# A change to a kernel

A Trainium2 kernel in raw Bass. Each change is traced through the code before it is run; then its result is given, and at the end why.

## The inputs

From the reference program:

~~~python
kernel_name = 'mk_adj_seq_d4_adj_r2_502f45'
~~~

The reference program's inputs, by name, type and shape:

~~~text
x: float32 [32, 256, 256]
adj: float32 [32, 256, 256]
L0_gnn_Wq: float32 [256, 256]
L0_gnn_bq: float32 [256]
L0_gnn_Wk: float32 [256, 256]
L0_gnn_bk: float32 [256]
L0_gnn_Wv: float32 [256, 256]
L0_gnn_bv: float32 [256]
L0_gnn_Wo: float32 [256, 256]
L0_gnn_bo: float32 [256]
L0_gnn_gamma: float32 [256]
L0_gnn_beta: float32 [256]
L1_gnn_W_q: float32 [256, 256]
L1_gnn_b_q: float32 [256]
L1_gnn_W_k: float32 [256, 256]
L1_gnn_b_k: float32 [256]
L1_gnn_W_v: float32 [256, 256]
L1_gnn_b_v: float32 [256]
L1_gnn_w_g: float32 [512]
L1_gnn_b_g: float32 []
L2_gnn_W_fc: float32 [256, 256]
L2_gnn_b_fc: float32 [256]
L2_gnn_w_q: float32 [256, 1]
L2_gnn_b_q: float32 [1]
L2_gnn_w_k: float32 [256, 1]
L2_gnn_b_k: float32 [1]
L3_gnn_Wq: float32 [256, 256]
L3_gnn_bq: float32 [256]
L3_gnn_Wk: float32 [256, 256]
L3_gnn_bk: float32 [256]
L3_gnn_Wv: float32 [256, 256]
L3_gnn_bv: float32 [256]
L3_gnn_Wo: float32 [256, 256]
L3_gnn_bo: float32 [256]
L3_gnn_gamma: float32 [256]
L3_gnn_beta: float32 [256]
~~~

## The kernel

This version passes the check below. Parts that the changes do not touch are left out, as marked.

~~~python
from contextlib import ExitStack
import concourse.bass as bass
from concourse import mybir
F32 = mybir.dt.float32
F32R = mybir.dt.float32r
BF16 = mybir.dt.bfloat16
ALU = mybir.AluOpType
ACT = mybir.ActivationFunctionType
AX_X = mybir.AxisListType.X
P = 128
LAYERS = 4
MHA_LAYERS = (0, 1, 3)
LN_LAYERS = (0, 3)
WT_LAYERS = (1, 3)
GAT = 2
GROUP = 8
RING = 8
LN_EPS = 1e-5
LOG_EPS = 1e-9
ADJ_MIN = 1e-8
MASKED = -1e30
NEG_BIG = -1e9
SLOPE = 0.01
K_LO, K_HI, Q_HI, Q_LO = range(4)
WEIGHTS = ("q0", "k0", "v0", "q1", "k1", "v1", "fc", "q3", "k3", "v3")
ROWS = ("v0", "v1", "v3", "o0", "o3")
class Item:
    def __init__(self, k, group, layer, slot, before):
        self.k, self.group, self.l, self.slot = k, group, layer, slot
        self.batch = group * GROUP + slot
        self.mha, self.ln = layer in MHA_LAYERS, layer in LN_LAYERS
        self.mi = sum(i.mha for i in before)
        self.li = sum(i.ln for i in before)
        self.gi = sum(i.l == GAT for i in before)
        self.i0 = sum(i.l == 0 for i in before)
        self.i1 = sum(i.l == 1 for i in before)
        self.wi = sum(i.l in WT_LAYERS for i in before)
        self.ar = sum(i.l in (0, GAT) for i in before)
        self.ac = sum(i.mha for i in before)
def all_items(batches):
    items = []
    for group in range(batches // GROUP):
        for layer in range(LAYERS):
            for slot in range(GROUP):
                items.append(Item(len(items), group, layer, slot, items))
    return items
MHA_PLAN = (("T", -1, 60, 1, 0), ("Q", 0, 61, 1, 0), ("P", 1, 62, 1, 0), ("V", 2, 63, 1, 0),
            ("S", 4, 10, 2, 2), ("M", 8, 20, 1, 0), ("E", 9, 10, 2, 2), ("A", 12, 30, 4, 1),
            ("N", 14, 40, 2, 2), ("F", 18, 50, 2, 1), ("H", 19, 55, 1, 0))
LN_PLAN = (("B", 20, 15, 1, 0), ("Z", 21, 80, 1, 0), ("Y", 22, 85, 1, 0))
GAT_PLAN = (("T", -1, 60, 1, 0), ("G", 1, 61, 2, 0), ("J", 4, 65, 1, 0), ("K", 5, 66, 1, 0), ("L", 6, 67, 1, 0),
            ("X", 9, 68, 1, 0), ("W", 10, 69, 1, 0), ("C", 13, 71, 1, 0))
def schedule(items):
    at = []
    def put(tick, place, stage, item, c=0):
        at.append((tick, place, item.k, stage, item, c))
    for i in items:
        start = 4 * i.k
        for stage, tick, place, n, step in (MHA_PLAN if i.mha else GAT_PLAN) + (LN_PLAN if i.ln else ()):
            for c in range(n):
                put(start + tick + c * step, place, stage, i, c)
        if i.l == 0:
            put(start - 6, 1, "LX", i)
        if i.l in (0, GAT):
            put(start - 4, 2, "LR", i)
            put(start + 1, 90, "PR", i)
        if i.mha:
            put(start + 1, 3, "LC", i)
            put(start + 5, 90, "PC", i)
        if i.l == LAYERS - 1:
            put(start + 24, 0, "OUT", i)
    for n in range(1, len(WEIGHTS)):
        put(max(n - 4, -1), 95, "I", items[0], n)
    at.sort(key=lambda x: x[:3] + (x[5],))
    return [(stage, item, c) for _, _, _, stage, item, c in at]
GX_STAGES = {"T": "x", "Q": "q", "P": "k", "V": "v", "M": "m", "K": "kb", "W": "pt", "C": "av"}
def gnn_stack(nc, x, adj, adj_t, w, out):
    B, N, D = x.shape
    H, DH = 8, D // 8
    T = N // P
    C = D // P
    G = P // DH
    SCALE = 1.0 / float(DH) ** 0.5
    CH = C * T
    assert N == 2 * P and D == 2 * P
    items = all_items(B)
    order = schedule(items)
    mha = [i for i in items if i.mha]
    gats = [i for i in items if i.l == GAT]
    items_l0 = [i for i in items if i.l == 0]
    gx_use, gx_list, sc_use, sc_list, ring_use = {}, [], {}, [], {}
    def plan_gx(what, i):
        gx_use[what, i.k] = len(gx_list)
        gx_list.append((what, i))
    for stage, i, c in order:
        if stage in GX_STAGES:
            plan_gx(GX_STAGES[stage], i)
            if stage == "P" and i.l == 1:
                plan_gx("ca", i)
        elif stage == "F" and c == 0:
            plan_gx("f", i)
        elif stage == "G":
            plan_gx(f"fp{c}", i)
        if stage in ("S", "E"):
            sc_use[stage, i.k, c] = len(sc_list)
            sc_list.append((stage, i, c))
        if stage == "E":
            for t in range(T):
                ring_use[i.k, T * c + t] = len(ring_use)
        elif stage == "L":
            ring_use[i.k, 0] = len(ring_use)
    with ExitStack() as ctx:
        def sb(name, shape, dt=F32):
            return ctx.enter_context(nc.sbuf_tensor(name, shape, dt))
        def sem(name):
            return ctx.enter_context(nc.semaphore(name))
        def sbs(name, n, shape, dt=F32):
            return [sb(f"{name}{j}", shape, dt) for j in range(n)]
        def sems(name, n):
            return [sem(f"{name}{j}") for j in range(n)]
        gx = [ctx.enter_context(nc.psum_tensor(f"gx{j}", [P, 512], F32)) for j in range(2)]
        od = [ctx.enter_context(nc.psum_tensor(f"od{j}", [P, 512], F32)) for j in range(C)]
        sc = ctx.enter_context(nc.psum_tensor("sc", [P, G, T * N], F32))
        w_hi = {n: sb(f"wh_{n}", [P, C, D + 2 * (n == "fc")], F32R) for n in WEIGHTS}
        w_lo = {n: sb(f"wl_{n}", [P, C, D + 2 * (n == "fc")], F32R) for n in WEIGHTS}
        w_o = {l: sb(f"wo{l}", [P, C, D]) for l in LN_LAYERS}
        w_ca = sb("w_ca", [P, C, 2])
        ca_hi, ca_lo = sb("ca_hi", [P, C, 2], F32R), sb("ca_lo", [P, C, 2], F32R)
        cr_hi, cr_lo = sb("cr_hi", [P, C, P], F32R), sb("cr_lo", [P, C, P], F32R)
        b_col = {n: sb(f"bc_{n}", [P, C]) for n in ("q0", "k0", "q1", "k1", "q3", "k3")}
        ln_row = {n: sb(f"lr_{n}", [P, D]) for n in ("g0", "g3", "e0", "e3")}
        fc_row = sb("fc_row", [P, D + 2])
        b_qk2 = sb("b_qk2", [P, 2])
        bg_row = sb("bg_row", [P, 2])
        eps_col = sb("eps_col", [P, 1])
        log_eps_col = sb("log_eps_col", [P, 1])
        row_sel = sb("row_sel", [P, 1])
        bias_rows = sb("bias_rows", [P, len(ROWS), D], F32R)
        ident = sb("ident", [P, P])
        ident_b = sb("ident_b", [P, P], BF16)
        ones_r = sb("ones_r", [P, P], F32R)
        ones = ones_r[:].bitcast(F32)
        xs = sb("xs", [P, GROUP, T, D])
        xt_hi = sbs("xt_hi", 2, [P, C, N], F32R)
        xt_lo = sbs("xt_lo", 2, [P, C, N], F32R)
        qk = sbs("qk", 4, [P, 4, C, N], F32R)
        vf = sbs("vf", 4, [P, T, D + 2])
        ring = sb("ring", [P, RING, G, N])
        negm = sbs("negm", 2, [P, C, T, G])
        negp = sbs("negp", 2, [P, C * T, P])
# ... lines 151 to 153 left out
        rden = sbs("rden", C, [P, N])
        o_t = sbs("o_t", 2, [P, C, N])
        bn6 = sbs("bn6", 2, [P, T, 6])
        mv = sbs("mv", 2, [P, T, 2])
# ... lines 158 to 167 left out
        r2 = sbs("r2", 2, [P, T])
        flat = ring[:].rearrange("p r g n -> p (r g n)")
        row_raw = flat[0:2, 0:len(ROWS) * D].rearrange("p (r d) -> p r d", r=len(ROWS))
        row_hi = flat[0:2, 1280:1280 + len(ROWS) * D].rearrange("p (r d) -> p r d", r=len(ROWS))
        w_qk2 = flat[:, 2560:2560 + 2 * D].rearrange("p (j d) -> p j d", j=2)
        junk = flat[:, 3072:3072 + D]
        staged = {n: flat[:, 3328 + 516 * j:3328 + 516 * (j + 1)].rearrange("p (c d) -> p c d", c=C) for j, n in enumerate(WEIGHTS[:-1])}
        staged[WEIGHTS[-1]] = xs[:, GROUP - 1]
        w_raw = [sem(f"w_raw{n}") for n in range(len(WEIGHTS))]
        w_plain, w_first = sem("w_plain"), sem("w_first")
        w_hi_set, w_lo_set = sem("w_hi_set"), sem("w_lo_set")
        consts_set, cols_set = sem("consts_set"), sem("cols_set")
        rows_set, fc_set, cw_set = sem("rows_set"), sem("fc_set"), sem("cw_set")
        gx_full = sems("gx_full", 2)
        s_full, e_full, av_done = sem("s_full"), sem("e_full"), sem("av_done")
        x_loaded, stored = sems("x_loaded", GROUP), sems("stored", GROUP)
        adjr_loaded, adjc_loaded = sems("adjr_loaded", 3), sems("adjc_loaded", 3)
# ... lines 185 to 188 left out
        m_hi_set, m_lo_set = sem("m_hi_set"), sem("m_lo_set")
        exped, weighted = sem("exped"), sem("weighted")
        rden_set, o_set = sem("rden_set"), sem("o_set")
        f_set, stats_set, mv_set, std_set = sem("f_set"), sem("stats_set"), sem("mv_set"), sem("std_set")
        rstd_set, nmr_set, y_set = sem("rstd_set"), sem("nmr_set"), sem("y_set")
# ... lines 194 to 197 left out
        p2_set, p2t_set, r2_set, x_gat_set = sem("p2_set"), sem("p2t_set"), sem("r2_set"), sem("x_gat_set")
        def gx_of(what, i):
            return gx[gx_use[what, i.k] % 2]
        def gx_sem(what, i):
            return gx_full[gx_use[what, i.k] % 2]
        def gx_count(what, i):
            return gx_use[what, i.k] // 2 + 1
        def gx_emptied(what, i):
            old, j = gx_list[gx_use[what, i.k] - 2]
            return {"x": (xt_lo_set, j.k + 1), "q": (qk_lo_set, 4 * j.mi + 2), "k": (qk_lo_set, 4 * j.mi + 4),
                    "ca": (gate_set, j.i1 + 1), "v": (v_set, j.mi + 1), "m": (m_lo_set, j.mi + 1),
                    "f": (f_set, j.mi + 1), "fp0": (fp_set, 2 * j.gi + 1), "fp1": (fp_set, 2 * j.gi + 2),
                    "kb": (lg_set, j.gi + 1), "pt": (p2t_set, j.gi + 1), "av": (x_gat_set, j.gi + 1)}[old]
        def sc_emptied(stage, i, c):
            old, j, d = sc_list[sc_use[stage, i.k, c] - 1]
            return (maxed if old == "S" else exped), CH * j.mi + T * d + T
        def x_ready(i):
            if i.l == 0:
                return x_loaded[i.slot], 16 * (i.group + 1)
            j = items[i.k - GROUP]
            return (x_ln_set, j.li + 1) if j.ln else (f_set, j.mi + 1) if j.mha else (x_gat_set, j.gi + 1)
        def ring_slot(i, c):
            return ring_use[i.k, c] % RING
        def terms(hi_a, lo_a, hi_b, lo_b):
            return ((hi_a, hi_b), (hi_a, lo_b), (lo_a, hi_b))
# ... lines 223 to 226 left out
        first_plain = [(b_col["q0"][:], w["bq0"]), (b_col["k0"][:], w["bk0"])]
        plain = [(row_raw[:, j, :], w[f"b{n}"].to_broadcast([2, D])) for j, n in enumerate(ROWS)]
        plain += [(b_col[n][:], w[f"b{n}"]) for n in ("q1", "k1", "q3", "k3")]
        plain += [(w_o[l][:], w[f"o{l}"].rearrange("(c p) e -> p c e", p=P)) for l in LN_LAYERS]
        plain += [(w_ca[:], w["g1"].rearrange("p (c k) -> p c k", c=C))]
        plain += [(ln_row[n][:], w[f"b{n}"].to_broadcast([P, D])) for n in ("g0", "e0", "g3", "e3")]
        plain += [(fc_row[:, 0:D], w["bfc"].to_broadcast([P, D]))]
        plain += [(w_qk2[:, j, :], w[n].to_broadcast([P, D])) for j, n in enumerate(("wq2", "wk2"))]
        plain += [(b_qk2[:, j:j + 1], w[n].to_broadcast([P, 1])) for j, n in enumerate(("bq2", "bk2"))]
        plain += [(bg_row[:], w["bg"].rearrange("k o -> o k").to_broadcast([P, 2]))]
        FC_STEPS = 2 * (C + 1) + 1
        CONSTS = 9
        ROW_STEPS = 11
        CW_STEPS = 2 + 2 * C
        block = ctx.enter_context(nc.Block())
        @block.sync
        def _(sp):
            def load_weight(n):
                name = WEIGHTS[n]
                sp.dma_start(staged[name][:, :, 0:D], w[name].rearrange("(c p) e -> p c e", p=P))\
                    .then_inc(w_raw[n], 16)
            rows_of = [a for a in items if a.l in (0, GAT)]
            for s, i, c in order:
                if s == "LX":
                    if i.k == GROUP - 1:
                        sp.wait_ge(w_lo_set, len(WEIGHTS))
                    if i.group:
                        sp.wait_ge(stored[i.slot], 16 * i.group)
                    sp.dma_start(xs[:, i.slot], x_all[i.batch]).then_inc(x_loaded[i.slot], 16)
                    if i.k == 0:
                        for dst, src in first_plain:
                            sp.dma_start(dst, src).then_inc(w_first, 16)
                        for n in range(3):
                            load_weight(n)
                elif s == "LR":
# ... lines 262 to 268 left out
                    if i.k == 0:
                        for dst, src in plain:
                            sp.dma_start(dst, src).then_inc(w_plain, 16)
                        for n in range(3, len(WEIGHTS)):
                            load_weight(n)
                elif s == "LC":
                    if i.ac >= 3:
# ... lines 276 to 278 left out
                        else:
                            sp.wait_ge(weighted, CH * j.wi + CH)
                    sp.dma_start(adj_c[i.ac % 3][:], adj_t_all[i.batch]).then_inc(adjc_loaded[i.ac % 3], 16)
                elif s == "OUT":
# ... lines 283 to 287 left out
        def _(pool):
            pool.memset(ident[:], 0.0).then_inc(consts_set, 1)
            pool.memset(ones, 1.0).then_inc(consts_set, 1)
            pool.memset(eps_col[:], LN_EPS).then_inc(consts_set, 1)
            pool.memset(log_eps_col[:], LOG_EPS).then_inc(consts_set, 1)
# ... lines 293 to 295 left out
            pool.wait_ge(consts_set, 5)
            pool.tensor_copy(ident_b[:], ident[:]).then_inc(consts_set, 1)
            pool.memset(bias_rows[:].bitcast(F32), 0.0).then_inc(consts_set, 1)
            for n in range(2):
                pool.memset(negp[n][:], 0.0).then_inc(consts_set, 1)
# ... lines 301 to 303 left out
            for g in range(G):
                pool.wait_ge(rows_set, 3 + g)
                pool.memset(row_sel[DH * g:DH * g + 2], -1.0).then_inc(rows_set, 1)
            pool.wait_ge(rows_set, 3 + G)
            for g in range(G):
                if g:
                    pool.wait_ge(rows_set, 3 + G + g)
                pool.memset(row_sel[DH * g:DH * g + 1], 0.0).then_inc(rows_set, 1)
            pool.wait_ge(rows_set, ROW_STEPS)
            pool.wait_ge(w_first, 32)
            pool.tensor_scalar(b_col["q0"][:], b_col["q0"][:], SCALE, None, ALU.mult).then_inc(cols_set, 1)
            pool.wait_ge(w_plain, 16 * len(plain))
            for name in ("q1", "q3"):
                pool.tensor_scalar(b_col[name][:], b_col[name][:], SCALE, None, ALU.mult).then_inc(cols_set, 1)
            def diagonal(buf):
                return buf[:].rearrange("p t (s n) -> p (t s) n", s=T)[:, 0:2 * T:T + 1, :]
            eye = ident[:].unsqueeze(1).to_broadcast([P, T, P])
            for s, i, c in order:
                if s == "PR":
                    buf = adj_r[i.ar % 3]
                    pool.wait_ge(adjr_loaded[i.ar % 3], 16 * (i.ar // 3 + 1))
                    if i.l == 0:
# ... lines 326 to 329 left out
                        pool.tensor_scalar(mask_r[i.i0 % 2][:], buf[:], 0.0, MASKED, ALU.is_le, ALU.mult)\
                            .then_inc(mask_r_set, 1)
                    else:
                        pool.tensor_scalar(buf[:], buf[:], 1.0, -NEG_BIG, ALU.subtract, ALU.mult).then_inc(nb_set, 1)
                elif s == "PC":
# ... lines 335 to 343 left out
                    elif i.l == 1:
                        pool.tensor_tensor(buf[:], buf[:], log_eps_col[:].unsqueeze(1).to_broadcast([P, T, N]), ALU.add)\
                            .then_inc(wt_set, 1)
                    else:
                        pool.tensor_scalar(buf[:], buf[:], ADJ_MIN, None, ALU.max).then_inc(wt_set, 1)
                elif s == "E" and i.l in WT_LAYERS:
                    if c == 0:
                        pool.wait_ge(wt_set, i.wi + 1)
                    for t in range(T):
                        pool.wait_ge(exped, CH * i.mi + T * c + t + 1)
                        part = ring[:, ring_slot(i, T * c + t)]
                        pool.tensor_tensor(part, part, adj_c[i.ac % 3][:, t, :].unsqueeze(1).to_broadcast([P, G, N]),
                                           ALU.mult).then_inc(weighted, 1)
                elif s == "Y":
                    pool.wait_ge(y_set, T * i.li + T)
# ... lines 359 to 363 left out
        def _(pe):
            def project(dst, stat, mov, first=True):
                for c in range(C):
                    for n, (st, mv_) in enumerate(terms(stat[0], stat[1], mov[0], mov[1])):
                        mm = pe.matmul(dst, st(c), mv_(c), start=(first and c == 0 and n == 0), stop=(c == C - 1 and n == 2))
                return mm
            pe.wait_ge(consts_set, CONSTS)
            for s, i, c in order:
                xh, xl = xt_hi[i.k % 2], xt_lo[i.k % 2]
                newcomer = i.group == 0 and i.slot == 0
                if s == "T":
                    pe.wait_ge(*x_ready(i))
                    if gx_use["x", i.k] >= 2:
                        pe.wait_ge(*gx_emptied("x", i))
                    for h in range(C):
                        for t in range(T):
                            mm = pe.transpose(gx_of("x", i)[:, h * N + t * P:h * N + (t + 1) * P],
                                              xs[:, i.slot, t, h * P:(h + 1) * P], ident[:])
                    mm.then_inc(gx_sem("x", i), 1)
                elif s in "QP":
                    what = "q" if s == "Q" else "k"
                    name = f"{what}{i.l}"
                    if newcomer:
                        pe.wait_ge(w_lo_set, WEIGHTS.index(name) + 1)
                    if s == "Q":
                        pe.wait_ge(xt_lo_set, i.k + 1)
                    if gx_use[what, i.k] >= 2:
                        pe.wait_ge(*gx_emptied(what, i))
                    wh, wl = w_hi[name], w_lo[name]
                    for m in range(C):
                        mm = project(gx_of(what, i)[:, m * N:(m + 1) * N],
                                     [lambda h, m=m: wh[:, h, m * P:(m + 1) * P],
                                      lambda h, m=m: wl[:, h, m * P:(m + 1) * P]],
                                     [lambda h: xh[:, h, :], lambda h: xl[:, h, :]])
                    mm.then_inc(gx_sem(what, i), 1)
                    if s == "P" and i.l == 1:
                        if newcomer:
                            pe.wait_ge(cw_set, CW_STEPS)
                        pe.wait_ge(*gx_emptied("ca", i))
                        dst = gx_of("ca", i)
                        project(dst[:, 0:N], [lambda h: cr_hi[:, h, :], lambda h: cr_lo[:, h, :]],
                                [lambda h: xh[:, h, :], lambda h: xl[:, h, :]])
                        for t in range(T):
                            mm = project(dst[:, N + 2 * t:N + 2 * t + 2],
                                         [lambda h, t=t: xh[:, h, t * P:(t + 1) * P],
                                          lambda h, t=t: xl[:, h, t * P:(t + 1) * P]],
                                         [lambda h: ca_hi[:, h, :], lambda h: ca_lo[:, h, :]])
                        mm.then_inc(gx_sem("ca", i), 1)
                elif s == "V":
                    name = f"v{i.l}"
                    if newcomer:
                        pe.wait_ge(w_lo_set, WEIGHTS.index(name) + 1)
                    if i.k == 0:
                        pe.wait_ge(rows_set, ROW_STEPS + 2)
                    pe.wait_ge(*gx_emptied("v", i))
                    wh, wl = w_hi[name], w_lo[name]
                    for t in range(T):
                        dst = gx_of("v", i)[:, t * D:(t + 1) * D]
                        pe.matmul(dst, ones_r[:], bias_rows[:, ROWS.index(name), :], start=True, stop=False)
                        mm = project(dst,
                                     [lambda h, t=t: xh[:, h, t * P:(t + 1) * P],
                                      lambda h, t=t: xl[:, h, t * P:(t + 1) * P]],
                                     [lambda h: wh[:, h, :], lambda h: wl[:, h, :]], first=False)
                    mm.then_inc(gx_sem("v", i), 1)
                elif s in "SE":
                    if c == 0:
                        if s == "S":
                            pe.wait_ge(qk_lo_set, 4 * i.mi + 4)
                            if i.l == 0:
                                pe.wait_ge(mask_r_set, i.i0 + 1)
                            if i.l == 1:
                                pe.wait_ge(c_lo_set, i.i1 + 1)
                        else:
                            pe.wait_ge(m_lo_set, i.mi + 1)
                            if i.l == 0:
                                pe.wait_ge(mask_c_set, i.i0 + 1)
                    if sc_use[s, i.k, c]:
                        pe.wait_ge(*sc_emptied(s, i, c))
                    pairs = ((Q_HI, K_HI), (Q_HI, K_LO), (Q_LO, K_HI)) if s == "S" else \
                        ((K_HI, Q_HI), (K_LO, Q_HI), (K_HI, Q_LO))
                    extra = m_rows[i.mi % 2][:, c, :] if s == "E" else c_rows[i.i1 % 2][:] if i.l == 1 else None
                    buf = qk[i.mi % 4]
                    if i.l == 0:
                        for g in range(G):
                            pe.matmul(sc[:, g, :], ident_b[:], (mask_r if s == "S" else mask_c)[i.i0 % 2][:]
                                      .rearrange("p t n -> p (t n)"), start=True, stop=False, skip_group_check=True)
                    for t in range(T):
                        for n, (a, b) in enumerate(pairs):
                            for g in range(G):
                                rows = slice(DH * g, DH * (g + 1))
                                mm = pe.matmul(sc[:, g, t * N:(t + 1) * N], buf[rows, a, c, t * P:(t + 1) * P],
                                               buf[rows, b, c, :], start=(n == 0 and i.l != 0),
                                               stop=(n == 2 and extra is None), skip_group_check=(i.l == 0))
                        if extra is not None:
                            for g in range(G):
                                rows = slice(DH * g, DH * g + 2)
                                mm = pe.matmul(sc[:, g, t * N:(t + 1) * N], ones_r[rows, :], extra[rows, :],
                                               start=False, stop=True, skip_group_check=(i.l == 0))
                    mm.then_inc(s_full if s == "S" else e_full, 1)
                elif s == "M":
                    pe.wait_ge(negp_set, i.mi + 1)
                    pe.wait_ge(*gx_emptied("m", i))
                    for n in range(C * T):
                        mm = pe.transpose(gx_of("m", i)[:, n * P:(n + 1) * P], negp[i.mi % 2][:, n, :], ident[:])
                    mm.then_inc(gx_sem("m", i), 1)
                elif s == "A":
                    t, grp = c % T, c // T
                    if c == 0:
                        pe.wait_ge(v_set, i.mi + 1)
                    if t == 0 and i.mi:
                        pe.wait_ge(o_set, C * (i.mi - 1) + grp + 1)
                    if i.l == 0:
                        pe.wait_ge(exped, CH * i.mi + c + 1)
                    else:
                        pe.wait_ge(weighted, CH * i.wi + c + 1)
                    for half in range(2):
                        for g in range(G):
                            head = G * grp + g
                            lhs = ones[:, 0:DH] if half else vf[i.k % 4][:, t, head * DH:(head + 1) * DH]
                            mm = pe.matmul(od[grp][DH * g:DH * (g + 1), half * N:(half + 1) * N], lhs,
                                           ring[:, ring_slot(i, c), g, :], start=(t == 0 and half == 0),
                                           stop=(t == T - 1), skip_group_check=True)
                    if t == T - 1:
                        mm.then_inc(av_done, 1)
                elif s == "F":
                    t = c
                    if t == 0:
                        pe.wait_ge(o_set, C * i.mi + C)
                        pe.wait_ge(*gx_emptied("f", i))
                    if i.ln:
                        if newcomer:
                            pe.wait_ge(w_plain, 16 * len(plain))
                        dst = gx_of("f", i)[:, t * D:(t + 1) * D]
                        pe.matmul(dst, ones_r[:], bias_rows[:, ROWS.index(f"o{i.l}"), :], start=True, stop=False)
                        for h in range(C):
                            mm = pe.matmul(dst, o_t[i.mi % 2][:, h, t * P:(t + 1) * P], w_o[i.l][:, h, :],
                                           start=False, stop=(h == C - 1))
                    else:
                        for h in range(C):
                            mm = pe.transpose(gx_of("f", i)[:, t * D + h * P:t * D + (h + 1) * P],
                                              o_t[i.mi % 2][:, h, t * P:(t + 1) * P], ident[:])
                    if t == T - 1:
                        mm.then_inc(gx_sem("f", i), 1)
                elif s == "G":
                    t, what = c, f"fp{c}"
                    if newcomer:
                        pe.wait_ge(w_lo_set, WEIGHTS.index("fc") + 1)
                    if t == 0:
                        pe.wait_ge(xt_lo_set, i.k + 1)
                    pe.wait_ge(*gx_emptied(what, i))
                    project(gx_of(what, i)[:, 0:D + 2],
                            [lambda h: xh[:, h, t * P:(t + 1) * P], lambda h: xl[:, h, t * P:(t + 1) * P]],
                            [lambda h: w_hi["fc"][:, h, :], lambda h: w_lo["fc"][:, h, :]]).then_inc(gx_sem(what, i), 1)
                elif s == "K":
                    pe.wait_ge(dk_set, T * i.gi + T)
                    pe.wait_ge(*gx_emptied("kb", i))
                    for t in range(T):
                        mm = pe.matmul(gx_of("kb", i)[:, t * P:(t + 1) * P], ones, dk[i.gi % 2][:, t, :],
                                       start=True, stop=True)
                    mm.then_inc(gx_sem("kb", i), 1)
                elif s == "W":
                    p2 = ring[:, ring_slot(i, 0)].rearrange("p g n -> p (g n)")
                    pe.wait_ge(p2_set, T * i.gi + T)
                    pe.wait_ge(*gx_emptied("pt", i))
                    for j in range(T):
                        for t in range(T):
                            mm = pe.transpose(gx_of("pt", i)[:, j * N + t * P:j * N + (t + 1) * P],
                                              p2[:, t * N + j * P:t * N + (j + 1) * P], ident[:])
                    mm.then_inc(gx_sem("pt", i), 1)
                elif s == "C":
                    p2t = ring[:, ring_slot(i, 0)].rearrange("p g n -> p (g n)")
                    pe.wait_ge(p2t_set, i.gi + 1)
                    pe.wait_ge(*gx_emptied("av", i))
                    for t in range(T):
                        for j in range(T):
                            mm = pe.matmul(gx_of("av", i)[:, t * D:(t + 1) * D],
                                           p2t[:, 512 + j * N + t * P:512 + j * N + (t + 1) * P],
                                           vf[i.k % 4][:, j, 0:D], start=(j == 0), stop=(j == T - 1))
                    mm.then_inc(gx_sem("av", i), 1)
        @block.scalar
        def _(act):
            def split(n):
                name = WEIGHTS[n]
                act.wait_ge(w_raw[n], 16)
                if name == "fc":
                    act.wait_ge(fc_set, FC_STEPS)
                act.activation(w_hi[name][:], staged[name][:, :, 0:D + 2 * (name == "fc")], ACT.Copy,
                               scale=SCALE if name[0] == "q" else 1.0).then_inc(w_hi_set, 1)
            split(0)
            for s, i, c in order:
                newcomer = i.group == 0 and i.slot == 0
                if s == "I":
                    split(c)
                elif s == "T":
                    act.wait_ge(gx_sem("x", i), gx_count("x", i))
                    act.activation(xt_hi[i.k % 2][:].rearrange("p c n -> p (c n)"), gx_of("x", i)[:], ACT.Copy)\
                        .then_inc(xt_hi_set, 1)
                elif s in "QP" and i.mha:
                    what, slot = ("q", Q_HI) if s == "Q" else ("k", K_HI)
                    if newcomer:
                        act.wait_ge(cols_set, 1 if i.l == 0 else 3)
                        act.wait_ge(w_first, 32)
                    act.wait_ge(gx_sem(what, i), gx_count(what, i))
                    for h in range(C):
                        act.activation(qk[i.mi % 4][:, slot, h, :], gx_of(what, i)[:, h * N:(h + 1) * N], ACT.Identity,
                                       bias=b_col[f"{what}{i.l}"][:, h:h + 1]).then_inc(qk_hi_set, 1)
                    if s == "P" and i.l == 1:
                        act.wait_ge(gx_sem("ca", i), gx_count("ca", i))
                        act.activation(c_rows[i.i1 % 2][:], gx_of("ca", i)[:, 0:N], ACT.Copy).then_inc(c_hi_set, 1)
                elif s == "V":
                    act.wait_ge(gx_sem("v", i), gx_count("v", i))
                    act.activation(vf[i.k % 4][:, :, 0:D], gx_of("v", i)[:].rearrange("p (t d) -> p t d", t=T), ACT.Copy)\
                        .then_inc(v_set, 1)
                elif s == "M":
                    act.wait_ge(gx_sem("m", i), gx_count("m", i))
                    act.activation(m_rows[i.mi % 2][:].rearrange("p c n -> p (c n)"), gx_of("m", i)[:], ACT.Copy)\
                        .then_inc(m_hi_set, 1)
                elif s == "E":
                    if i.k == 0 and c == 0:
                        act.wait_ge(rows_set, ROW_STEPS + 2)
                        act.wait_ge(w_lo_set, len(WEIGHTS))
                    act.wait_ge(e_full, C * i.mi + c + 1)
                    for t in range(T):
                        dst, src = ring[:, ring_slot(i, T * c + t)], sc[:, :, t * N:(t + 1) * N]
                        if i.l == 1:
                            act.activation(dst, src, ACT.Exp, bias=gate[i.i1 % 4][:, t, 1:2]).then_inc(exped, 1)
                        else:
                            act.activation(dst, src, ACT.Exp).then_inc(exped, 1)
                elif s == "Z":
                    act.wait_ge(mv_set, T * i.li + T)
# ... lines 594 to 599 left out
                elif s == "J":
                    act.wait_ge(fp_set, T * i.gi + T)
                    for t in range(T):
                        act.activation(dk[i.gi % 2][:, t, :], ident[:], ACT.Copy, scale=vf[i.k % 4][:, t, D + 1:D + 2])\
                            .then_inc(dk_set, 1)
                elif s == "X":
                    buf = ring[:, ring_slot(i, 0)].rearrange("p g n -> p (g n)")
                    act.wait_ge(m2_set, i.gi + 1)
                    if i.gi >= 2:
# ... lines 609 to 612 left out
                elif s == "W":
                    buf = ring[:, ring_slot(i, 0)].rearrange("p g n -> p (g n)")
                    act.wait_ge(gx_sem("pt", i), gx_count("pt", i))
                    act.activation(buf[:, 512:1024], gx_of("pt", i)[:], ACT.Copy).then_inc(p2t_set, 1)
        @block.vector
        def _(dve):
            def split(n):
                name = WEIGHTS[n]
                dve.wait_ge(w_hi_set, n + 1)
                dve.scalar_tensor_tensor(out=w_lo[name][:], in0=staged[name][:, :, 0:D + 2 * (name == "fc")],
                                         scalar=SCALE if name[0] == "q" else 1.0, in1=w_hi[name][:].bitcast(F32),
                                         op0=ALU.mult, op1=ALU.subtract).then_inc(w_lo_set, 1)
            def extend_fc():
                dve.wait_ge(w_raw[WEIGHTS.index("fc")], 16)
                ext = staged["fc"]
                n = 0
# ... lines 629 to 639 left out
            def split_rows():
                dve.wait_ge(w_plain, 16 * len(plain))
                dve.wait_ge(rows_set, ROW_STEPS)
                dve.tensor_copy(row_hi.bitcast(F32R), row_raw).then_inc(rows_set, 1)
                dve.wait_ge(rows_set, ROW_STEPS + 1)
                dve.scalar_tensor_tensor(out=bias_rows[0:2, :, :], in0=row_hi, scalar=row_sel[0:2, 0:1], in1=row_raw,
                                         op0=ALU.mult, op1=ALU.add).then_inc(rows_set, 1)
            def split_ca():
                dve.tensor_copy(ca_hi[:], w_ca[:]).then_inc(cw_set, 1)
                dve.wait_ge(cw_set, 1)
                dve.tensor_tensor(ca_lo[:], w_ca[:], ca_hi[:].bitcast(F32), ALU.subtract).then_inc(cw_set, 1)
                dve.wait_ge(cw_set, 2)
                for dst, src in ((cr_hi, ca_hi), (cr_lo, ca_lo)):
                    for h in range(C):
                        dve.tensor_copy(dst[:, h, :].rearrange("p (g r) -> p g r", g=G)[:, :, 0:2],
                                        src[:, h, 1:2].bitcast(F32).unsqueeze(1).to_broadcast([P, G, 2])).then_inc(cw_set, 1)
            split(0)
            dve.wait_ge(consts_set, CONSTS)
            for s, i, c in order:
# ... lines 659 to 671 left out
                elif s in "QP" and i.mha:
                    what, hi, lo = ("q", Q_HI, Q_LO) if s == "Q" else ("k", K_HI, K_LO)
                    for h in range(C):
                        if h == 0:
                            dve.wait_ge(qk_hi_set, 4 * i.mi + (2 if s == "Q" else 4))
                        dve.scalar_tensor_tensor(out=qk[i.mi % 4][:, lo, h, :], in0=gx_of(what, i)[:, h * N:(h + 1) * N],
                                                 scalar=b_col[f"{what}{i.l}"][:, h:h + 1],
                                                 in1=qk[i.mi % 4][:, hi, h, :].bitcast(F32),
                                                 op0=ALU.add, op1=ALU.subtract).then_inc(qk_lo_set, 1)
                    if s == "P" and i.l == 1:
                        dve.wait_ge(c_hi_set, i.i1 + 1)
                        rows = c_rows[i.i1 % 2]
                        dve.scalar_tensor_tensor(out=rows[:], in0=rows[:].bitcast(F32), scalar=row_sel[:],
                                                 in1=gx_of("ca", i)[:, 0:N], op0=ALU.mult, op1=ALU.add).then_inc(c_lo_set, 1)
                        dve.tensor_tensor(gate[i.i1 % 4][:], gx_of("ca", i)[:, N:N + 2 * T].rearrange("p (t k) -> p t k", t=T),
                                          bg_row[:].unsqueeze(1).to_broadcast([P, T, 2]), ALU.add).then_inc(gate_set, 1)
                elif s == "S":
                    dve.wait_ge(s_full, C * i.mi + c + 1)
                    for t in range(T):
                        dve.tensor_reduce(negm[i.mi % 2][:, c, t, :], sc[:, :, t * N:(t + 1) * N], AX_X, ALU.max,
                                          negate=True).then_inc(maxed, 1)
                    if c == C - 1:
                        neg = negm[i.mi % 2]
                        pad = negp[i.mi % 2][:].rearrange("p n (g r) -> p n g r", g=G)[:, :, :, 0:2]
                        dve.wait_ge(maxed, CH * i.mi + CH)
                        if i.l == 1:
                            dve.wait_ge(gate_set, i.i1 + 1)
# ... lines 699 to 716 left out
                elif s == "N":
                    grp = c
                    dve.wait_ge(av_done, C * i.mi + grp + 1)
                    dve.reciprocal(rden[grp][:], od[grp][:, N:2 * N]).then_inc(rden_set, 1)
                    dve.wait_ge(rden_set, C * i.mi + grp + 1)
                    dve.tensor_tensor(o_t[i.mi % 2][:, grp, :], od[grp][:, 0:N], rden[grp][:], ALU.mult).then_inc(o_set, 1)
                elif s == "H":
                    dve.wait_ge(gx_sem("f", i), gx_count("f", i))
                    dve.tensor_tensor(xs[:, i.slot], gx_of("f", i)[:].rearrange("p (t d) -> p t d", t=T), xs[:, i.slot],
                                      ALU.add).then_inc(f_set, 1)
# ... lines 727 to 740 left out
                elif s == "G":
                    t, what = c, f"fp{c}"
                    dve.wait_ge(gx_sem(what, i), gx_count(what, i))
                    dve.tensor_tensor(vf[i.k % 4][:, t, :], gx_of(what, i)[:, 0:D + 2], fc_row[:], ALU.add)\
                        .then_inc(fp_set, 1)
                elif s == "L":
# ... lines 747 to 749 left out
                    dve.wait_ge(fp_set, T * i.gi + T)
                    dve.wait_ge(gx_sem("kb", i), gx_count("kb", i))
                    for t in range(T):
                        lg = dve.scalar_tensor_tensor(out=buf[:, t * N:(t + 1) * N], in0=gx_of("kb", i)[:, 0:N],
# ... lines 754 to 762 left out
                    dve.tensor_reduce(m2[i.gi % 2][:], buf[:, 512:1024].rearrange("p (t n) -> p t n", t=T), AX_X, ALU.max,
                                      negate=True).then_inc(m2_set, 1)
                elif s == "C":
                    dve.wait_ge(p2_set, T * i.gi + T)
                    dve.reciprocal(r2[i.gi % 2][:], s2[i.gi % 2][:]).then_inc(r2_set, 1)
                    dve.wait_ge(r2_set, i.gi + 1)
                    dve.wait_ge(gx_sem("av", i), gx_count("av", i))
                    for t in range(T):
                        xg = dve.scalar_tensor_tensor(out=xs[:, i.slot, t, :], in0=gx_of("av", i)[:, t * D:(t + 1) * D],
# ... lines 772 to 774 left out
def kernel(**inputs):
# ... lines 776 to 779 left out
    def col(v):
        return np.ascontiguousarray(v.reshape(-1, P).T)
# ... lines 782 to 803 left out
    ap = {k: nc.dram_tensor(f"in_{k}", v.shape, mybir.dt.from_np(v.dtype), kind="ExternalInput").ap()
          for k, v in arrays.items()}
    out = nc.dram_tensor("out", f["x"].shape, F32, kind="ExternalOutput").ap()
# ... lines 807 to 810 left out
~~~

## The check

Each version is built for the chip and then run in the instruction-level simulator with its race detector on. The run must end, and the outputs must be finite and agree with the reference within bounds. A version can fail by a data race, a semaphore race, a deadlock, NaN or inf, wrong values, a read of memory that it has not written, or a refusal by the build. The simulator fills memory that was never written with NaN and refuses most reads of bytes that still belong to an earlier tile.

## Change 1, to the kernel above

~~~diff
--- before.py
+++ after.py
@@ -44,12 +44,12 @@
             for slot in range(GROUP):
                 items.append(Item(len(items), group, layer, slot, items))
     return items
-MHA_PLAN = (("T", -1, 60, 1, 0), ("Q", 0, 61, 1, 0), ("P", 1, 62, 1, 0), ("V", 2, 63, 1, 0),
-            ("S", 4, 10, 2, 2), ("M", 8, 20, 1, 0), ("E", 9, 10, 2, 2), ("A", 12, 30, 4, 1),
-            ("N", 14, 40, 2, 2), ("F", 18, 50, 2, 1), ("H", 19, 55, 1, 0))
-LN_PLAN = (("B", 20, 15, 1, 0), ("Z", 21, 80, 1, 0), ("Y", 22, 85, 1, 0))
-GAT_PLAN = (("T", -1, 60, 1, 0), ("G", 1, 61, 2, 0), ("J", 4, 65, 1, 0), ("K", 5, 66, 1, 0), ("L", 6, 67, 1, 0),
-            ("X", 9, 68, 1, 0), ("W", 10, 69, 1, 0), ("C", 13, 71, 1, 0))
+MHA_PLAN = (("T", 0, 60, 1, 0), ("Q", 1, 61, 1, 0), ("P", 1, 62, 1, 0), ("V", 3, 63, 1, 0),
+            ("S", 4, 10, 2, 2), ("M", 8, 5, 1, 0), ("E", 9, 10, 2, 2), ("A", 12, 30, 2, 2),
+            ("N", 12, 40, 2, 2), ("F", 15, 64, 1, 0), ("H", 16, 4, 1, 0))
+LN_PLAN = (("B", 16, 15, 1, 0), ("Z", 17, 80, 1, 0), ("Y", 18, 85, 1, 0))
+GAT_PLAN = (("T", 0, 60, 1, 0), ("G", 1, 61, 2, 0), ("J", 3, 65, 1, 0), ("K", 4, 66, 1, 0), ("L", 5, 67, 1, 0),
+            ("X", 8, 68, 1, 0), ("W", 9, 69, 1, 0), ("C", 12, 71, 1, 0))
 def schedule(items):
     at = []
     def put(tick, place, stage, item, c=0):
@@ -68,7 +68,7 @@
             put(start + 1, 3, "LC", i)
             put(start + 5, 90, "PC", i)
         if i.l == LAYERS - 1:
-            put(start + 24, 0, "OUT", i)
+            put(start + 20, 0, "OUT", i)
     for n in range(1, len(WEIGHTS)):
         put(max(n - 4, -1), 95, "I", items[0], n)
     at.sort(key=lambda x: x[:3] + (x[5],))
@@ -97,7 +97,7 @@
             plan_gx(GX_STAGES[stage], i)
             if stage == "P" and i.l == 1:
                 plan_gx("ca", i)
-        elif stage == "F" and c == 0:
+        elif stage == "F":
             plan_gx("f", i)
         elif stage == "G":
             plan_gx(f"fp{c}", i)
@@ -467,43 +467,40 @@
                         mm = pe.transpose(gx_of("m", i)[:, n * P:(n + 1) * P], negp[i.mi % 2][:, n, :], ident[:])
                     mm.then_inc(gx_sem("m", i), 1)
                 elif s == "A":
-                    t, grp = c % T, c // T
-                    if c == 0:
+                    grp = c
+                    if grp == 0:
                         pe.wait_ge(v_set, i.mi + 1)
-                    if t == 0 and i.mi:
+                    if i.mi:
                         pe.wait_ge(o_set, C * (i.mi - 1) + grp + 1)
-                    if i.l == 0:
-                        pe.wait_ge(exped, CH * i.mi + c + 1)
-                    else:
-                        pe.wait_ge(weighted, CH * i.wi + c + 1)
-                    for half in range(2):
-                        for g in range(G):
-                            head = G * grp + g
-                            lhs = ones[:, 0:DH] if half else vf[i.k % 4][:, t, head * DH:(head + 1) * DH]
-                            mm = pe.matmul(od[grp][DH * g:DH * (g + 1), half * N:(half + 1) * N], lhs,
-                                           ring[:, ring_slot(i, c), g, :], start=(t == 0 and half == 0),
-                                           stop=(t == T - 1), skip_group_check=True)
-                    if t == T - 1:
-                        mm.then_inc(av_done, 1)
+                    for t in range(T):
+                        if i.l == 0:
+                            pe.wait_ge(exped, CH * i.mi + T * grp + t + 1)
+                        else:
+                            pe.wait_ge(weighted, CH * i.wi + T * grp + t + 1)
+                        for half in range(2):
+                            for g in range(G):
+                                head = G * grp + g
+                                lhs = ones[:, 0:DH] if half else vf[i.k % 4][:, t, head * DH:(head + 1) * DH]
+                                mm = pe.matmul(od[grp][DH * g:DH * (g + 1), half * N:(half + 1) * N], lhs,
+                                               ring[:, ring_slot(i, T * grp + t), g, :], start=(t == 0 and half == 0),
+                                               stop=(t == T - 1), skip_group_check=True)
+                    mm.then_inc(av_done, 1)
                 elif s == "F":
-                    t = c
-                    if t == 0:
-                        pe.wait_ge(o_set, C * i.mi + C)
-                        pe.wait_ge(*gx_emptied("f", i))
-                    if i.ln:
-                        if newcomer:
-                            pe.wait_ge(w_plain, 16 * len(plain))
+                    pe.wait_ge(o_set, C * i.mi + C)
+                    pe.wait_ge(*gx_emptied("f", i))
+                    if newcomer and i.ln:
+                        pe.wait_ge(w_plain, 16 * len(plain))
+                    for t in range(T):
                         dst = gx_of("f", i)[:, t * D:(t + 1) * D]
-                        pe.matmul(dst, ones_r[:], bias_rows[:, ROWS.index(f"o{i.l}"), :], start=True, stop=False)
-                        for h in range(C):
-                            mm = pe.matmul(dst, o_t[i.mi % 2][:, h, t * P:(t + 1) * P], w_o[i.l][:, h, :],
-                                           start=False, stop=(h == C - 1))
-                    else:
-                        for h in range(C):
-                            mm = pe.transpose(gx_of("f", i)[:, t * D + h * P:t * D + (h + 1) * P],
-                                              o_t[i.mi % 2][:, h, t * P:(t + 1) * P], ident[:])
-                    if t == T - 1:
-                        mm.then_inc(gx_sem("f", i), 1)
+                        if i.ln:
+                            pe.matmul(dst, ones_r[:], bias_rows[:, ROWS.index(f"o{i.l}"), :], start=True, stop=False)
+                            for h in range(C):
+                                mm = pe.matmul(dst, o_t[i.mi % 2][:, h, t * P:(t + 1) * P], w_o[i.l][:, h, :],
+                                               start=False, stop=(h == C - 1))
+                        else:
+                            for h in range(C):
+                                mm = pe.transpose(dst[:, h * P:(h + 1) * P], o_t[i.mi % 2][:, h, t * P:(t + 1) * P], ident[:])
+                    mm.then_inc(gx_sem("f", i), 1)
                 elif s == "G":
                     t, what = c, f"fp{c}"
                     if newcomer:
~~~

### Trace

**Step 1. The hunks in order.**
- Plans: MHA T -1→0, Q 0→1, V 2→3, M place 20→5. A becomes two stages at 12 and 14. N moves to 12 and 14, F is one stage at 15 place 64, H is at 16 place 4.
- LN_PLAN: B/Z/Y at 16/17/18. GAT_PLAN: T 0, J 3, K 4, L 5, X 8, W 9, C 12; G stays at 1, place 61.
- OUT: 24→20.
- `plan_gx("f", i)` drops its `c == 0` test. This touches the gx bank numbering.
- PE "A": one stage per `grp`, looping over t inside. Touches od, ring, v_set, o_set, exped, weighted, av_done.
- PE "F": one stage with both t. Touches gx "f", o_t, w_o, o_set, w_plain.

**Step 2. The A stage.** For c = 0 and 1 it waits `o_set, C * (i.mi - 1) + grp + 1`, then `CH * i.mi + T * grp + t + 1` on exped or the matching weighted count. With grp=1, t=1 that is CH·mi+4, the same as the old c=3. The ring index `ring_slot(i, T * grp + t)` equals the old `ring_slot(i, c)`. av_done still rises once per grp, after the last matmul of t=1, and the Trainium skill's TensorE page has matmuls complete in program order. N waits `C * i.mi + grp + 1` and matches. A at (12, 30) precedes N at (12, 40). Nothing is lost.

**Step 3. The F stage.** `F` has n=1, so exactly one "f" use per MHA item is planned. The waits are o_set C·mi+C (N ends at tick 14, F is at 15) and gx_emptied. `dst[:, h * P:(h + 1) * P]` with dst starting at t·D is the same address as before. The w_plain wait remains for newcomer LN items. One increment of the gx semaphore remains.

**Step 4. Ring, vf and o_t reuse.** Where only MHA items use the ring, each takes 4 of 8 slots, so E(k) at 4k+9 reuses the slots of k-2. A(k-2) runs at 4k+4 and 4k+6, before E(k) on the PE queue, and exp waits on e_full. vf with `i.k % 4`: V(k+4) is at 4k+19 and A(k) ends at 4k+14. o_t with mi%2: N(k+2) is at 4k+20 and F(k) at 4k+15, and N needs av_done from PE work issued after F(k). These are all ordered by the printed waits.

**Step 5. Startup.** Item 0: T at tick 0, Q and P at 1, V at 3. gx uses are x=0, q=1, k=2, v=3. k waits for x (xt_lo_set 1), which is produced at T. v waits for q (qk_lo_set 2), produced at Q. Weight splits "I" lie at ticks -1 to 5, while E of item 0, which needs w_lo_set 10, is at tick 9. It runs through.

**Step 6. Does a gx bank get refilled before the stage that empties it?** PE waits `gx_emptied`, the evacuation of the use two back. Every engine walks the same `order`, so the danger is a use whose evacuation is in a later stage. Most are emptied in their own stage. The exceptions are "f" (filled at F, emptied at H by DVE) and "kb" (filled at K, emptied at L by DVE).

For "f": F is at (4k+15, 64), H at (4k+16, 4). Between them lies only J (tick ≡ 3, place 65), plus SP or PR work. No gx use intervenes; M at place 5 comes after H. That pair is safe.

**Step 7. The "kb" pair.** First GAT item: layer 2 slot 0, k=16, start 64.
- T(17): start 68, tick 68, place 60.
- K(16): tick 68, place 66.
- C(14), X(15): items 14 and 15 are layer 1, MHA, so absent.
- G(17) c=0 and c=1: tick 69, place 61.
- L(16): tick 69, place 67.

Other gx stages at tick 69 before place 67: Q and P would have to belong to item 17, which is GAT. M is at ticks ≡ 0, V and F at ticks ≡ 3. So if kb(16) is use u, fp0(17) is u+1 and fp1(17) is u+2.

PE at G(17), c=1: `pe.wait_ge(*gx_emptied(what, i))` looks up `gx_list[u+2-2]` = ("kb", item 16), giving `(lg_set, j.gi + 1)` = (lg_set, 1). The bank is the same.

**Step 8. Who raises lg_set, and can it get there?** The read of kb is in the DVE branch `elif s == "L"`, as `lg = dve.scalar_tensor_tensor(... in0=gx_of("kb", i)...`. Its increment line is among the ones left out, but an increment reporting kb emptied cannot come before that read. On DVE the order is G(17) c=0, G(17) c=1, then L(16). At c=1 DVE executes `dve.wait_ge(gx_sem(what, i), gx_count(what, i))`. kb(16) brought that semaphore to u//2+1; fp1(17) asks for u//2+2. Only PE's project for fp1(17), held behind lg_set ≥ 1, adds it. Hence PE waits for DVE's L(16), and DVE waits for PE's G(17) c=1 first. That is a cycle.

**Step 9. Could something else break the cycle?** lg_set is 0 before the first GAT item's L, so no older count satisfies it. Before the change K was at 5 and L at 6: K(16) at (69, 66) came after G(17) at (69, 61), and L(16) at tick 70 met no G between. The PE uses that could come there, such as C or F and V, did not put a blocking DVE G before L. The shift of K and L by one tick with G left at 1 created the overlap. In a middle trip, k=18, C(16) adds av at u+1, so even fp0(19) waits for kb(18).

**Step 10. Remaining places.** M(k) at (4k+8, 5) needs negp from S at 4k+6, which is earlier. sc alternates with its emptying in the same S or E stage. Y at 18 precedes OUT at 20. The adj wait lines for LR, and part of LC, are left out and are not judged. No earlier fault appears in layers 0 and 1.

**Step 11. Weighing.** Steps 2 to 6 close. Step 8 is a fixed cycle independent of timing, first met at item 17. The forecast is a hang between PE in G and DVE in G.

Verdict before the run: it deadlocks (chance of passing: 3 in 100).

### Result

The version deadlocked.

~~~text
DeadlockException: Deadlock detected!
simulate(): machine quiescent with 39 timeline(s) still parked — deadlock:
  core 0 I-144: parked on SemWait { wait: SyncWait { sync_type: semaphore, id: 180, ant_name: Some("lg_set"), wait_mode: sem_ge_imm, wait_value: Some(1), wait_reg: None }, receive_overhead_ns: 0 }
  core 0 I-26176: parked on SemWait { wait: SyncWait { sync_type: semaphore, id: 122, ant_name: Some("e_full"), wait_mode: sem_ge_imm, wait_value: Some(32), wait_reg: None }, receive_overhead_ns: 8 }
  core 0 I-28954: parked on SemWait { wait: SyncWait { sync_type: semaphore, id: 119, ant_name: Some("gx_full0"), wait_mode: sem_ge_imm, wait_value: Some(55), wait_reg: None }, receive_overhead_ns: 7 }
[cut]
~~~

## Trying a fix

Step 8 holds: `lg_set` 1 is also the value PE waits for before fp1(17), and `gx_full0` 55 is DVE's wait for that same use, number 108, kb(16) being 106. `e_full` 32 is E(15), c=1, queued behind. L must precede G and Q within its tick.

~~~diff
--- before.py
+++ after.py
@@ -49,5 +49,5 @@
             ("N", 12, 40, 2, 2), ("F", 15, 64, 1, 0), ("H", 16, 4, 1, 0))
 LN_PLAN = (("B", 16, 15, 1, 0), ("Z", 17, 80, 1, 0), ("Y", 18, 85, 1, 0))
-GAT_PLAN = (("T", 0, 60, 1, 0), ("G", 1, 61, 2, 0), ("J", 3, 65, 1, 0), ("K", 4, 66, 1, 0), ("L", 5, 67, 1, 0),
+GAT_PLAN = (("T", 0, 60, 1, 0), ("G", 1, 61, 2, 0), ("J", 3, 65, 1, 0), ("K", 4, 66, 1, 0), ("L", 5, 60, 1, 0),
             ("X", 8, 68, 1, 0), ("W", 9, 69, 1, 0), ("C", 12, 71, 1, 0))
 def schedule(items):
~~~

At place 60, L(k) precedes G(k+1), and L(23) precedes Q(24). Only C(k-2) fills gx between K and L, and it needs x(k+1), already emptied. E at place 10 still precedes L, so ring numbering is unchanged. F to H stays clear. The remaining risk is a left-out wait in LR, B or Z that the shortened plans upset; the recounted distances make that unlikely. Chance of passing: 88 in 100.

The patched version passed the check.

The run confirms that no wait blocks and no race arises in the patched version, which was not run on a chip. It cures the fault by order alone, but `L`(k)'s DVE work now precedes the draining of fp0(k+1). "L must precede G and Q within its tick" is too strong: with `K` at tick 5, place 66, `L` could stay at place 67. That alternative was not run. The forecast's remark on left-out waits was a guess.

## Why change 1 failed

The rule comes from the code: each engine walks `order`, and a use of a two-bank rotation waits for the emptying of the use two before it. So an engine must reach its emptying stage before it waits for that later use to be filled. Before the change `K` at (5, 66) followed `G`, and `L` came at tick 6 before the next `G` or `Q`. A chip would hang too (not run); the Trainium skill's "Debugging Trainium Hangs" names unsatisfiable semaphore waits as a cause.

The trace in hindsight. The real cause was reached, and Step 8 decided it.

Step 6 has one false detail: between `F` and `H` "lies only J (tick ≡ 3, place 65), plus SP or PR work". `PR` is put at start + 1, place 90, so at ticks ≡ 1, never in that interval. Its conclusion that no gx use intervenes still holds.

Step 8 rested on a left-out line for the `lg_set` increment, bounding it by the printed read in `L`; the parked wait agrees. The result shows that startup and the items before the cycle did not block first. The left-out adjacency waits were not judged, and the pass shows that they cause no failure in the patched version, which keeps every tick of the change.

To carry over. When stages in a static order are moved over a rotating set of buffers, list the uses between each stage that fills a buffer and the later stage that empties it. Check that no engine must wait for a refill of that buffer before it reaches its own emptying stage.
